# A change to a kernel

A Trainium2 kernel in Tile for eight cores. Each change is traced through the code before it is run; then its result is given, and at the end why.

## The inputs

From the reference program:

~~~python
kernel_name = 'mk_hybrid_d1_jaxref_r8_ee8180'
~~~

The reference program's inputs, by name, type and shape, before any split over the cores:

~~~text
L0_attn_a_x: bfloat16 [16, 256, 128]
L0_attn_a_Wq: bfloat16 [128, 128]
L0_attn_a_bq: bfloat16 [128]
L0_attn_a_Wk: bfloat16 [128, 128]
L0_attn_a_bk: bfloat16 [128]
L0_attn_a_Wv: bfloat16 [128, 128]
L0_attn_a_bv: bfloat16 [128]
L0_attn_a_Wp: bfloat16 [128, 128]
L0_attn_a_bp: bfloat16 [128]
L0_attn_b_Wq: bfloat16 [128, 128]
L0_attn_b_bq: bfloat16 [128]
L0_attn_b_Wk: bfloat16 [128, 128]
L0_attn_b_bk: bfloat16 [128]
L0_attn_b_Wv: bfloat16 [128, 128]
L0_attn_b_bv: bfloat16 [128]
L0_attn_b_Wo: bfloat16 [128, 128]
L0_attn_b_bo: bfloat16 [128]
L0_attn_b_rel_emb: bfloat16 [257, 8]
L0_ffn_gate_weight: bfloat16 [8, 128]
L0_ffn_w1: bfloat16 [8, 512, 128]
L0_ffn_b1: bfloat16 [8, 512]
L0_ffn_w2: bfloat16 [8, 128, 512]
L0_ffn_b2: bfloat16 [8, 128]
~~~

## The kernel

This version passes the check below.

~~~python
import contextlib
from statistics import NormalDist
import numpy as np
import ml_dtypes
import concourse.bass as bass
import concourse.tile as tile
from concourse import bass_isa, mybir
F32 = mybir.dt.float32
I32 = mybir.dt.int32
BF = mybir.dt.bfloat16
ALU = mybir.AluOpType
ACTF = mybir.ActivationFunctionType
AX = mybir.AxisListType
PEE = mybir.EngineType.PE
GROUP = [list(range(8))]
KTH = 4 * 128 * 6
NALL = 16 * 256 * 8
ROUNDS = 3
DAMP = 0.85
SAFE_ROUNDS = 16
EARLY, LATE = range(3), range(3, 8)
TOL = 12.0
SCALE = 8.0 ** -0.5
ZK = NormalDist().inv_cdf(KTH / NALL)
DENS = NALL * NormalDist().pdf(ZK)
def input_shard_spec():
    return {"L0_attn_a_x": (("core_a", "core_b", "hbm"), None, None)}
def _table(c):
    offs, o = {}, 0
    for k, v in c.items():
        offs[k] = (o, o + v.shape[1])
        o += v.shape[1]
    return np.concatenate([np.asarray(v, np.float32) for v in c.values()], axis=1).astype(ml_dtypes.bfloat16), offs
def _consts():
    p = np.arange(128)
    a = {"ident": np.eye(128), "maskp": (p[:, None] % 32) // 8 == np.arange(4)[None, :],
         "maskq": (p[:, None] % 64) // 8 == np.arange(8)[None, :], "maskt": 7 - (p[:, None] % 64) // 8 == np.arange(8)[None, :], "ones": np.ones((128, 128))}
    return _table(a)
def kernel(tc, ins, outs):
    nc = tc.nc
    V, S, G, PE, SY = nc.vector, nc.scalar, nc.gpsimd, nc.tensor, nc.sync
    out = outs[0]
    car, coff = _consts()
    I = {k[3:]: v for k, v in ins.items()}
    with contextlib.ExitStack() as outer:
        cp = outer.enter_context(tc.sbuf_pool(name="cp", bufs=1))
        pools = {}
        @contextlib.contextmanager
        def work_pools(tag):
            with contextlib.ExitStack() as es:
                pools["sb"] = es.enter_context(tc.sbuf_pool(name="sb" + tag, bufs=1))
                pools["wk"] = es.enter_context(tc.sbuf_pool(name="wk" + tag, bufs=2))
                pools["ps"] = es.enter_context(tc.psum_pool(name="ps" + tag, bufs=2))
                for k in range(2):
                    pools["bank%d" % k] = pools["ps"].tile([128, 512], F32, name="bank%d" % k, bufs=1)
                pools["n"], pools["c"] = 0, 256
                yield
        def K(shape, dt, name):
            return cp.tile(shape, dt, name=name)
        def T(shape, dt, name):
            return pools["sb"].tile(shape, dt, name=name)
        def big():
            return pools["ps"].tile([128, 1024], F32, tag="big", name="big", bufs=2)
        def acc():
            return pools["ps"].tile([128, 512], F32, tag="acc", name="acc", bufs=2)
        def sm(dt=F32):
            pools["n"] ^= 1
            t = pools["bank0"][:, pools["n"] * 256:pools["n"] * 256 + 256]
            return t if dt == F32 else t.bitcast(dt)
        def half():
            return pools["bank1"][:, 0:256]
        def small(n):
            c = pools["c"]
            pools["c"] = c + n
            assert c + n <= 512
            return pools["bank1"][:, c:c + n]
        def row(v):
            return v[:].rearrange("(o c) -> o c", o=1)
        fl = K([1, 1], I32, "fl")
        main = contextlib.ExitStack()
        main.enter_context(tc.block(schedule_with_timeline_sim=True))
        main.enter_context(work_pools(""))
        xb = K([128, 2, 2, 128], BF, "xb")
        SY.dma_start(out=xb[:].rearrange("p b i c -> p b (i c)"), in_=I["attn_a_x"][:, :, :].rearrange("b (p i) c -> p b (i c)", i=2))
        cst = K([128, car.shape[1]], BF, "cst")
        G.dma_start(out=cst[:], in_=nc.inline_tensor(car, name="ctab")[:, :])
        C = {k: cst[:, a:b] for k, (a, b) in coff.items()}
        ident = C["ident"]
        wa = T([128, 4, 128], BF, "wa")
        rowa = T([3, 128], BF, "rowa")
        for n, k in enumerate(["Wq", "Wk"]):
            SY.dma_start(out=wa[:, n], in_=I["attn_a_" + k][:, :])
        for n, k in enumerate(["bq", "bk", "bv"]):
            SY.dma_start(out=rowa[n:n + 1, :], in_=row(I["attn_a_" + k]))
        for n, k in enumerate(["Wv", "Wp"]):
            SY.dma_start(out=wa[:, 2 + n], in_=I["attn_a_" + k][:, :])
        prow = K([1, 2, 128], BF, "prow")
        SY.dma_start(out=prow[:, 0], in_=row(I["attn_a_bp"]))
        w1d = T([128, 1, 4096], BF, "w1d")
        SY.dma_start_transpose(out=w1d[:], in_=I["ffn_w1"][:, :, :].rearrange("e h d -> (e h) d"))
        w1b = T([128, 4096], BF, "w1b")
        wrow = nc.dram_tensor("w1_row", [1, 4096], BF)
        SY.dma_start(out=wrow[:, :], in_=w1d[0:1, 0, :])
        SY.dma_start(out=w1b[:], in_=wrow[:, :].broadcast_to([128, 4096]))
        gw = T([8, 128], BF, "gw")
        SY.dma_start(out=gw[:], in_=I["ffn_gate_weight"][:, :])
        rowb = T([3, 128], BF, "rowb")
        for n, k in enumerate(["bq", "bk", "bv"]):
            SY.dma_start(out=rowb[n:n + 1, :], in_=row(I["attn_b_" + k]))
        wb = T([128, 4, 128], BF, "wb")
        for n, k in enumerate(["Wq", "Wk", "Wv", "Wo"]):
            SY.dma_start(out=wb[:, n], in_=I["attn_b_" + k][:, :])
        rel = T([128, 3, 8], BF, "rel")
        V.memset(rel[:, 2], 0.0)
        SY.dma_start(out=rel[:, 0:2], in_=I["attn_b_rel_emb"][0:256, :].rearrange("(k p) d -> p k d", p=128))
        SY.dma_start(out=rel[0:1, 2], in_=I["attn_b_rel_emb"][256:257, :])
        w2T = K([128, 4, 1024], BF, "w2T")
        SY.dma_start_transpose(out=w2T[:], in_=I["ffn_w2"][:, :, :].rearrange("e d h -> (e d) h"))
        SY.dma_start(out=prow[:, 1], in_=row(I["attn_b_bo"]))
        b2r = K([8, 128], BF, "b2r")
        SY.dma_start(out=b2r[:], in_=I["ffn_b2"][:, :])
        S.preload_act_table_set("natural_log_exp_and_others")
        def rsqrt(out_ap, var_ap, nm):
            n = var_ap.shape[-1]
            v = T([128, n], F32, nm + "v")
            y = T([128, n], F32, nm + "y")
            h = T([128, n], F32, nm + "h")
            V.tensor_scalar(v[:], var_ap, 1e-5, None, ALU.add)
            V.tensor_scalar(y[:].bitcast(I32), v[:].bitcast(I32), -0.5, float(0x5F375A00), ALU.mult, ALU.add)
            for it in range(2):
                V.scalar_tensor_tensor(out=h[:], in0=y[:], scalar=-0.5, in1=y[:], op0=ALU.mult, op1=ALU.mult)
                V.tensor_tensor(out=h[:], in0=h[:], in1=v[:], op=ALU.mult)
                V.scalar_tensor_tensor(out=out_ap if it == 1 else y[:], in0=h[:], scalar=1.5, in1=y[:], op0=ALU.add, op1=ALU.mult)
        epst = K([128, 1], F32, "epst")
        V.memset(epst[:], 1e-5)
        def ln_stats(x, nm, on_act=False):
            st = T([128, 2, 6], F32, nm + "st")
            mv = T([128, 2, 2], F32, nm + "mv")
            rs = T([128, 2], F32, nm + "rs")
            for i in range(2):
                V.bn_stats(st[:, i], x[:, i])
            for i in range(2):
                V.bn_aggr(mv[:, i], st[:, i])
            if on_act:
                S.activation(rs[:], mv[:, :, 1], ACTF.Ln, bias=epst[:])
                S.activation(rs[:], rs[:], ACTF.Exp, scale=-0.5)
            else:
                rsqrt(rs[:], mv[:, :, 1], nm)
            return mv, rs
        def ln_apply(x, mv, rs, nm, aug=False, perm=False):
            xn = T([128, 2, 128], BF, nm + "xn")
            xnT = T([128, 256], BF, nm + "xnT")
            c0 = 1 if aug else 0
            if aug:
                G.memset(xn[:, :, 0:1], 1.0)
            t = sm(BF)
            for i in range(2):
                V.tensor_scalar(xn[:, i, c0:], x[:, i, c0:], mv[:, i, 0:1], rs[:, i:i + 1], ALU.subtract, ALU.mult)
                PE.transpose(t[:, i * 128:(i + 1) * 128], xn[:, i], ident)
            if perm:
                V.tensor_copy(xnT[:].rearrange("c (p i) -> c i p", i=2), t[:, 0:256].rearrange("c (i p) -> c i p", i=2))
            else:
                V.tensor_copy(xnT[:], t[:, 0:256])
            return xnT
        def layernorm(x, nm, perm=False, on_act=False):
            return ln_apply(x, *ln_stats(x, nm, on_act), nm, perm=perm)
        zst = K([128, 8], F32, "zst")
        zok = K([128, 8], F32, "zok")
        def minus_max(tiles, n):
            res = []
            for s_ap in tiles:
                c = pools["wk"].tile([128, n], F32, name="mmc", bufs=4)
                V.tensor_copy(c[:], s_ap)
                res.append(c)
            m = pools["wk"].tile([128, n], F32, name="mmm", bufs=2)
            V.tensor_tensor(out=m[:], in0=res[0][:], in1=res[1][:], op=ALU.max)
            ma = pools["wk"].tile([128, n], F32, name="mma", bufs=2)
            G.partition_all_reduce(ma[:], m[:], channels=128, reduce_op=bass_isa.ReduceOp.max)
            for c in res:
                V.tensor_tensor(out=c[:], in0=c[:], in1=ma[:], op=ALU.subtract)
            return res
        def finish_attn(y_ps, k, nm):
            yv = y_ps[:].rearrange("p (i h e) -> p i h e", i=2, h=16)
            rz = T([128, 2, 16], F32, nm + "rz")
            yn = T([128, 2, 128], BF, nm + "yn")
            V.reciprocal(rz[:], yv[:, :, :, 8])
            for i in range(2):
                V.tensor_tensor(out=yn[:, i].rearrange("p (h d) -> p h d", h=16), in0=yv[:, i, :, 0:8],
                                in1=rz[:, i].unsqueeze(2).broadcast_to([128, 16, 8]), op=ALU.mult)
            V.tensor_reduce(out=zst[:, 2 * k:2 * k + 1], in_=yv[:, :, :, 8], axis=AX.XY, op=ALU.max)
            V.tensor_reduce(out=zst[:, 2 * k + 1:2 * k + 2], in_=rz[:], axis=AX.XY, op=ALU.max)
            t = sm(BF)
            for i in range(2):
                PE.transpose(t[:, i * 128:(i + 1) * 128], yn[:, i], ident)
            return t
        def proj(yT, wT, prow_ap, x, nm):
            t = sm()
            PE.matmul(t[:, 0:256], lhsT=C["ones"][0:1, :], rhs=prow_ap.unsqueeze(1).broadcast_to([1, 2, 128]), start=True, stop=False)
            for i in range(2):
                PE.matmul(t[:, i * 128:(i + 1) * 128], lhsT=yT[:, i * 128:(i + 1) * 128], rhs=wT, start=False, stop=(i == 1))
            x2 = T([128, 2, 128], F32, nm)
            V.tensor_tensor(out=x2[:].rearrange("p a b -> p (a b)"), in0=t[:, 0:256], in1=x.rearrange("p a b -> p (a b)"), op=ALU.add)
            return x2
        sgn = T([128, 4, 128], BF, "sgn")
        alp = K([128, 4], F32, "alp")
        waT = K([128, 4, 128], BF, "waT")
        bca = K([128, 4], F32, "bca")
        am = K([128, 4], F32, "am")
        bm = K([128, 4], F32, "bm")
        def prep_qk():
            for n in range(2):
                S.activation(sgn[:, n], wa[:, n], ACTF.Sign)
                V.tensor_reduce(out=alp[:, n:n + 1], in_=wa[:, n], axis=AX.X, op=ALU.add, apply_absolute_value=True)
            V.tensor_scalar(alp[:, 0:2], alp[:, 0:2], 1.0 / 128, None, ALU.mult)
            t = sm(BF)
            for n in range(2):
                PE.transpose(t[:, n * 128:(n + 1) * 128], sgn[:, n], ident)
            S.copy(waT[:, 0:2].rearrange("p a b -> p (a b)"), t[:, 0:256])
            t = sm(BF)
            PE.transpose(t[:, 0:3], rowa[:], ident[0:3, 0:3])
            V.tensor_copy(bca[:, 0:3], t[:, 0:3])
            V.tensor_scalar(am[:], C["maskp"], alp[:, 1:2], None, ALU.mult)
            V.tensor_scalar(bm[:], C["maskp"], bca[:, 1:2], None, ALU.mult)
        def prep_vp():
            S.activation(sgn[:, 2:4], wa[:, 2:4], ACTF.Sign)
            V.tensor_reduce(out=alp[:, 2:4], in_=wa[:, 2:4], axis=AX.X, op=ALU.add, apply_absolute_value=True)
            V.tensor_scalar(alp[:, 2:4], alp[:, 2:4], 1.0 / 128, None, ALU.mult)
            V.tensor_scalar(sgn[:, 3], sgn[:, 3], alp[:, 3:4], None, ALU.mult)
            t = sm(BF)
            for n in range(2):
                PE.transpose(t[:, n * 128:(n + 1) * 128], sgn[:, 2 + n], ident)
            V.tensor_copy(waT[:, 2:4].rearrange("p a b -> p (a b)"), t[:, 0:256])
        A = {}
        def attn_a_qk(b, on_act):
            xnT = layernorm(xb[:, b], "la%d" % b, on_act=on_act)
            qT = T([128, 256], BF, "qTa%d" % b)
            km = T([128, 4, 256], BF, "kma%d" % b)
            t, t2 = sm(), half()
            PE.matmul(t[:, 0:256], lhsT=waT[:, 0], rhs=xnT[:], start=True, stop=True)
            PE.matmul(t2[:, 0:256], lhsT=waT[:, 1], rhs=xnT[:], start=True, stop=True)
            if on_act:
                S.activation(qT[:], t[:, 0:256], ACTF.Identity, bias=bca[:, 0:1], scale=alp[:, 0:1])
            else:
                V.tensor_scalar(qT[:], t[:, 0:256], alp[:, 0:1], bca[:, 0:1], ALU.mult, ALU.add)
            for p in range(4):
                V.tensor_scalar(km[:, p], t2[:, 0:256], am[:, p:p + 1], bm[:, p:p + 1], ALU.mult, ALU.add)
            A[b] = (xnT, qT, km)
        def attn_a_v(b):
            xnT, qT, km = A[b]
            A[b] = (qT, km, make_v(xnT, waT[:, 2], "vauga%d" % b))
        def make_v(xnT, wT, nm):
            vaug = T([128, 2, 16, 9], BF, nm)
            G.memset(vaug[:, :, :, 8:9], 1.0)
            t = acc()
            for i in range(2):
                PE.matmul(t[:, i * 128:(i + 1) * 128], lhsT=xnT[:, i * 128:(i + 1) * 128], rhs=wT, start=True, stop=True)
            V.tensor_copy(vaug[:, :, :, 0:8], t[:, 0:256].rearrange("p (i h d) -> p i h d", i=2, h=16))
            return vaug
        def attn_a_core(b, safe=False):
            qT, km, vaug = A[b]
            y_ps = acc()
            for p in range(4):
                for rr in range(2):
                    s_ps = big()
                    sv = s_ps[:].rearrange("p (r s t) -> p r s t", r=2, s=2)
                    for st in range(2):
                        for r2 in range(2):
                            r = rr * 2 + r2
                            PE.matmul(sv[:, r2, st], lhsT=km[32 * r:32 * r + 32, p, st * 128:st * 128 + 128],
                                      rhs=qT[32 * r:32 * r + 32, :], start=True, stop=True)
                    pt = pools["wk"].tile([128, 2, 2, 256], BF, name="pta", bufs=3)
                    if safe:
                        for r2 in range(2):
                            for st, c in enumerate(minus_max([sv[:, r2, st] for st in range(2)], 256)):
                                S.activation(pt[:, r2, st], c[:], ACTF.Exp, scale=SCALE)
                    else:
                        S.activation(pt[:].rearrange("p r s t -> p (r s t)"), s_ps[:], ACTF.Exp, scale=SCALE)
                    for r2 in range(2):
                        h = (rr * 2 + r2) * 4 + p
                        for tt in range(2):
                            o = y_ps[:, tt * 256 + h * 16:tt * 256 + h * 16 + 9]
                            for st in range(2):
                                PE.matmul(o, lhsT=pt[:, r2, st, tt * 128:tt * 128 + 128], rhs=vaug[:, st, h],
                                          start=(st == 0), stop=(st == 1))
            return y_ps
        def attn_a_out(b, y_ps):
            t = finish_attn(y_ps, b, "fa%d" % b)
            yT = T([128, 256], BF, "yTa%d" % b)
            V.tensor_scalar(yT[:], t[:, 0:256], alp[:, 2:3], bca[:, 2:3], ALU.mult, ALU.add)
            return proj(yT, waT[:, 3], prow[:, 0], xb[:, b], "x1_%d" % b)
        bcb = K([128, 3], F32, "bcb")
        wbT = K([128, 4, 128], BF, "wbT")
        gT = K([128, 8], F32, "gT")
        gtab = K([128, 504], BF, "gtab")
        w1T = K([128, 4096], BF, "w1T")
        def prep_f():
            gwa = T([8, 128], F32, "gwa")
            gm = T([8, 1], F32, "gm")
            V.tensor_reduce(out=gm[:], in_=gw[:], axis=AX.X, op=ALU.add)
            V.tensor_scalar(gm[:], gm[:], 1.0 / 128, None, ALU.mult)
            V.tensor_scalar(gwa[:], gw[:], gm[:], None, ALU.subtract)
            t = small(8)
            PE.transpose(t, gwa[:], identf[0:8, 0:8])
            V.tensor_copy(gT[:], t)
        def prep_w1():
            for q in range(4):
                c = slice(q * 1024, (q + 1) * 1024)
                V.tensor_tensor(out=w1T[:, c], in0=w1d[:, 0, c], in1=w1b[:, c], op=ALU.subtract)
            b1v = I["ffn_b1"][:, :].rearrange("(o e) h -> o (e h)", o=1)
            for q in range(2):
                SY.dma_start(out=w1T[0:1, q * 2048:(q + 1) * 2048], in_=b1v[:, q * 2048:(q + 1) * 2048])
        identf = K([128, 128], F32, "identf")
        G.tensor_copy(identf[:], ident)
        zrow = K([1, 512], BF, "zrow")
        G.memset(zrow[:], 0.0)
        mqf = K([128, 8], F32, "mqf")
        G.tensor_copy(mqf[:], C["maskq"])
        selq = K([128, 16, 64], BF, "selq")
        G.tensor_copy(selq[:].rearrange("p h (t d) -> p h t d", t=8), ident.rearrange("p (h d) -> p h d", h=16).unsqueeze(2).broadcast_to([128, 16, 8, 8]))
        def prep_b():
            t = sm(BF)
            for n in range(4):
                PE.transpose(t[:, n * 128:(n + 1) * 128], wb[:, n], ident)
            V.tensor_copy(wbT[:].rearrange("p a b -> p (a b)"), t[:, 0:512])
            t = sm(BF)
            PE.transpose(t[:, 0:3], rowb[:], ident[0:3, 0:3])
            V.tensor_copy(bcb[:], t[:, 0:3])
            t = sm(BF)
            R = T([8, 512], BF, "Rtab")
            for k in range(3):
                PE.transpose(t[0:8, k * 128:k * 128 + 128], rel[:, k], ident)
            V.tensor_copy(R[:, 128:385], t[0:8, 0:257])
            V.tensor_copy(R[:, 0:128], R[:, 128:129].broadcast_to([8, 128]))
            V.tensor_copy(R[:, 385:512], R[:, 384:385].broadcast_to([8, 127]))
            rd = nc.dram_tensor("rel_rows", [8, 512], BF)
            SY.dma_start(out=rd[:, :], in_=R[:])
            for r in range(2):
                SY.dma_start(out=gtab[64 * r:64 * r + 64, :], in_=bass.AP(rd, 1, [[1, 8], [512, 8], [1, 504]]))
        def attn_b_prep(b, x, on_act):
            xnT = layernorm(x[:], "lb%d" % b, perm=True, on_act=on_act)
            qT = T([128, 256], BF, "qTb%d" % b)
            kT = T([128, 256], BF, "kTb%d" % b)
            t, t2 = sm(), half()
            PE.matmul(t[:, 0:256], lhsT=wbT[:, 0], rhs=xnT[:], start=True, stop=True)
            PE.matmul(t2[:, 0:256], lhsT=wbT[:, 1], rhs=xnT[:], start=True, stop=True)
            V.tensor_scalar(qT[:], t[:, 0:256], bcb[:, 0:1], None, ALU.add)
            if on_act:
                S.activation(kT[:], t2[:, 0:256], ACTF.Identity, bias=bcb[:, 1:2])
            else:
                V.tensor_scalar(kT[:], t2[:, 0:256], bcb[:, 1:2], None, ALU.add)
            qm = T([128, 8, 256], BF, "qm%d" % b)
            qt = [T([128, 8, 8, 8], BF, "qt%d_%d" % (b, q)) for q in range(4)]
            for j in range(8):
                m = mqf[:, j:j + 1]
                if on_act and j % 3 == 0:
                    S.activation(qm[:, j], qT[:], ACTF.Copy, scale=m)
                else:
                    V.tensor_scalar(qm[:, j], qT[:], m, None, ALU.mult)
            for q in range(4):
                t = acc()
                for j in range(8):
                    for r in range(2):
                        PE.matmul(t[64 * r:64 * r + 64, j * 64:j * 64 + 64], lhsT=selq[:, 8 * r + j], rhs=qT[:, q * 64:q * 64 + 64], start=True, stop=True)
                V.tensor_tensor(out=qt[q][:], in0=t[:].rearrange("p (j a t) -> p j a t", j=8, a=8),
                                in1=C["maskt"].unsqueeze(1).unsqueeze(1).broadcast_to([128, 8, 8, 8]), op=ALU.mult)
            vaug = make_v(xnT, wbT[:, 2], "vaugb%d" % b)
            return kT, qm, qt, vaug
        def attn_b_core(b, kT, qm, qt, vaug, safe=False):
            P = pools["wk"].tile([128, 2, 16, 256], BF, name="ptb", bufs=2)
            Pv = P[:].rearrange("p s h (t i) -> p s h t i", i=2)
            def scores(st, g2):
                s_ps = big()
                sv = s_ps[:].rearrange("p (r j t) -> p r j t", r=2, j=8)
                for r in range(2):
                    PE.matmul(sv[:, r], lhsT=kT[64 * r:64 * r + 64, st * 128:st * 128 + 128], rhs=qm[64 * r:64 * r + 64, :, g2 * 64:g2 * 64 + 64], start=True, stop=False)
                for aa in range(8):
                    a = g2 * 8 + aa
                    u0 = st * 128 - 8 * a + 248
                    for r in range(2):
                        PE.matmul(sv[:, r, :, 8 * aa:8 * aa + 8], lhsT=gtab[64 * r:64 * r + 64, u0:u0 + 128],
                                  rhs=qt[g2][64 * r:64 * r + 64, :, aa], start=False, stop=(aa == 7))
                return s_ps
            def probs(st, g2, s_ap):
                S.activation(P[:, st, :, g2 * 64:g2 * 64 + 64], s_ap.rearrange("p (h t) -> p h t", h=16), ACTF.Exp, scale=SCALE)
            if safe:
                for g2 in range(4):
                    for st, c in enumerate(minus_max([scores(st, g2)[:] for st in range(2)], 1024)):
                        probs(st, g2, c[:])
            for st in range(2):
                for g2 in range(0 if safe else 4):
                    probs(st, g2, scores(st, g2)[:])
                if st == 0:
                    y_ps = acc()
                with tc.manual_schedule(engines={PEE}):
                    if st == 0:
                        PE.matmul(y_ps[:], lhsT=C["ones"][0:1, :], rhs=zrow[:], start=True, stop=False)
                    for tt in range(2):
                        for h in range(16):
                            PE.matmul(y_ps[:, tt * 256 + h * 16:tt * 256 + h * 16 + 9], lhsT=Pv[:, st, h, :, tt], rhs=vaug[:, st, h],
                                      start=False, stop=(st == 1 and tt == 1 and h == 15))
            return y_ps
        def attn_b_out(b, y_ps, x):
            t = finish_attn(y_ps, 2 + b, "fb%d" % b)
            yT = T([128, 256], BF, "yTb%d" % b)
            V.tensor_scalar(yT[:], t[:, 0:256], bcb[:, 2:3], None, ALU.add)
            return proj(yT, wbT[:, 3], prow[:, 1], x[:], "x3_%d" % b)
        onesf = K([128, 128], F32, "onesf")
        G.memset(onesf[:], 1.0)
        class FFN:
            def __init__(self, nm):
                self.nm = nm
                self.Aall = T([128, 2, 8, 17], F32, nm + "A")
                self.L = T([128, 2, 17], F32, nm + "L")
                G.memset(self.L[:, :, 16:17], 0.0)
                self.Y = T([128, 2, 8, 2, 128], BF, nm + "Y")
                self.xnT, self.x = [None, None], [None, None]
            def head(self, b, x, report=False):
                self.x[b] = x
                mv, rs = ln_stats(x[:], self.nm + "l%d" % b)
                t = sm()
                for i in range(2):
                    PE.transpose(t[:, i * 128:(i + 1) * 128], x[:, i], identf[:])
                xT = T([128, 256], F32, self.nm + "xT%d" % b)
                V.tensor_copy(xT[:], t[:, 0:256])
                tl = small(16)
                for i in range(2):
                    PE.matmul(tl[:, i * 8:i * 8 + 8], lhsT=xT[:, i * 128:(i + 1) * 128], rhs=gT[:], start=True, stop=True)
                V.tensor_tensor(out=self.L[:, b, 0:16].rearrange("p (i e) -> p i e", i=2), in0=tl.rearrange("p (i e) -> p i e", i=2),
                                in1=rs[:].unsqueeze(2).broadcast_to([128, 2, 8]), op=ALU.mult)
                if report:
                    V.tensor_scalar(zok[:], zst[:], 1e25, None, ALU.is_le, ALU.add, accum_out=self.L[:, b, 16:17])
                with tc.collective(replica_groups=GROUP, shared_outs=[self.Aall[:, b]], sems=1) as cc:
                    (recv,) = cc.sems
                    cc.remote_dma_broadcast_einops(self.Aall[:, b], self.L[:, b], remote_sem=recv, repeat="R p f -> S p R f")
                    cc.wait_inc(recv, 16, acquire=[self.Aall[:, b]])
                self.xnT[b] = ln_apply(x[:], mv, rs, self.nm + "l%d" % b, aug=True)
            def estimate(self):
                nm = self.nm
                Ah = self.Aall[:, 0:1, :, 0:16]
                Ac = T([128, 128], F32, nm + "Ac")
                V.tensor_copy(Ac[:].rearrange("p (r f) -> p r f", r=8), self.Aall[:, 0, :, 0:16])
                mo = T([128, 2], F32, nm + "mo")
                st = T([128, 6], F32, nm + "mst")
                mv = T([128, 2], F32, nm + "mmv")
                V.bn_stats(st[:], Ac[:])
                V.bn_aggr(mv[:], st[:])
                V.tensor_copy(mo[:, 0:1], mv[:, 0:1])
                V.scalar_tensor_tensor(out=mo[:, 1:2], in0=mv[:, 0:1], scalar=mv[:, 0:1], in1=mv[:, 1:2], op0=ALU.mult, op1=ALU.add)
                t = small(2)
                PE.matmul(t, lhsT=onesf[:], rhs=mo[:], start=True, stop=True)
                m = T([128, 2], F32, nm + "m")
                V.tensor_scalar(m[:], t, 1.0 / 128, None, ALU.mult)
                var = T([128, 1], F32, nm + "var")
                mm = T([128, 1], F32, nm + "mm")
                V.tensor_tensor(out=mm[:], in0=m[:, 0:1], in1=m[:, 0:1], op=ALU.mult)
                V.tensor_tensor(out=var[:], in0=m[:, 1:2], in1=mm[:], op=ALU.subtract)
                rs = T([128, 1], F32, nm + "srs")
                rsqrt(rs[:], var[:], nm + "s")
                sd = T([128, 1], F32, nm + "sd")
                V.tensor_tensor(out=sd[:], in0=rs[:], in1=var[:], op=ALU.mult)
                self.t0 = T([128, 3], F32, nm + "t0")
                self.ng = T([128, 2], F32, nm + "ng")
                V.scalar_tensor_tensor(out=self.t0[:, 0:1], in0=sd[:], scalar=ZK, in1=m[:, 0:1], op0=ALU.mult, op1=ALU.add)
                V.tensor_scalar(self.ng[:, 0:1], sd[:], -DAMP / DENS, None, ALU.mult)
                V.tensor_scalar(self.ng[:, 1:2], sd[:], -2.0 * DAMP / DENS, None, ALU.mult)
                for r in range(2):
                    self.newton(Ah, KTH // 256, self.ng[:, 1:2], self.t0[:, r:r + 1], self.t0[:, r + 1:r + 2])
            def below(self, src, k, ths):
                scr = pools["wk"].tile([128, 2, 8, 16], BF, name="scr")
                cn = pools["wk"].tile([128, len(ths)], BF, name="cn%d" % len(ths))
                with nc.allow_low_precision("integers up to 256 are exact in bf16"):
                    for n, th in enumerate(ths):
                        V.tensor_scalar(scr[:, 0:src.shape[1]], src, th, -k, ALU.is_lt, ALU.add, accum_out=cn[:, n:n + 1])
                t = small(len(ths))
                PE.matmul(t, lhsT=C["ones"], rhs=cn[:], start=True, stop=True)
                return t
            def newton(self, src, k, ng, t0, t1):
                c = self.below(src, k, [t0])
                V.scalar_tensor_tensor(out=t1, in0=c, scalar=ng, in1=t0, op0=ALU.mult, op1=ALU.add)
            def select(self):
                Af = self.Aall[:, :, :, 0:16]
                thr = T([128, ROUNDS], F32, self.nm + "thr")
                for r in range(ROUNDS):
                    self.newton(Af, KTH // 128, self.ng[:, 0:1], thr[:, r - 1:r] if r else self.t0[:, 2:3], thr[:, r:r + 1])
                self.gates(thr[:, ROUNDS - 1:ROUNDS])
            def gates(self, thr):
                self.thr = thr
                gt = self.gt = T([128, 32], F32, self.nm + "gt")
                V.scalar_tensor_tensor(out=gt[:].rearrange("p (b f) -> p b f", b=2), in0=self.L[:, :, 0:16], scalar=thr, in1=self.L[:, :, 0:16], op0=ALU.is_ge, op1=ALU.mult)
                self.gtT = T([8, 512], BF, self.nm + "gtT")
                for b in range(2):
                    t = half()
                    for i in range(2):
                        n = b * 2 + i
                        PE.transpose(t[0:8, i * 128:(i + 1) * 128], gt[:, n * 8:n * 8 + 8], identf[:])
                    V.tensor_copy(self.gtT[:, b * 256:b * 256 + 256], t[0:8, 0:256])
            def verify(self, ok):
                c = self.below(self.Aall[:, :, :, 0:16], KTH // 128, [self.thr])
                V.tensor_scalar(ok[:, 0:1], c[0:1, :], -1.0 - TOL, None, ALU.is_ge)
                V.tensor_scalar(ok[:, 1:2], c[0:1, :], -1.0 + TOL, None, ALU.is_le)
            def select_safe(self):
                nm = self.nm
                Af = self.Aall[:, :, :, 0:16]
                ab = T([128, 1], F32, nm + "ab")
                V.tensor_reduce(out=ab[:], in_=Af, axis=AX.XYZ, op=ALU.add, apply_absolute_value=True)
                t = sm()
                PE.matmul(t[:, 0:1], lhsT=onesf[:], rhs=ab[:], start=True, stop=True)
                lo = T([128, SAFE_ROUNDS + 1], F32, nm + "lo")
                wq = T([128, SAFE_ROUNDS], F32, nm + "wq")
                V.tensor_scalar(lo[:, 0:1], t[:, 0:1], -1.0001 / KTH, None, ALU.mult)
                W = 1.0001 / KTH + 1.0001 / (NALL - KTH + 1)
                for r in range(SAFE_ROUNDS):
                    V.tensor_scalar(wq[:, r:r + 1], t[:, 0:1], W * 4.0 ** -(r + 1), None, ALU.mult)
                for r in range(SAFE_ROUNDS):
                    th = pools["wk"].tile([128, 3], F32, name="th")
                    nn = pools["wk"].tile([128, 1], F32, name="nn")
                    s3 = pools["wk"].tile([128, 3], F32, name="s3")
                    for j in range(3):
                        V.tensor_scalar(th[:, j:j + 1], wq[:, r:r + 1], float(j + 1), lo[:, r:r + 1], ALU.mult, ALU.add)
                    c = self.below(Af, KTH // 128, [th[:, j:j + 1] for j in range(3)])
                    V.tensor_scalar(s3[:], c, -0.5, None, ALU.is_lt, ALU.add, accum_out=nn[:])
                    V.scalar_tensor_tensor(out=lo[:, r + 1:r + 2], in0=nn[:], scalar=wq[:, r:r + 1], in1=lo[:, r:r + 1], op0=ALU.mult, op1=ALU.add)
                self.gates(lo[:, SAFE_ROUNDS:SAFE_ROUNDS + 1])
            def experts(self, b, es, dst=None, src=None, out=None):
                for e in es:
                    h_ps = big()
                    for j in range(4):
                        PE.matmul(h_ps[:, j * 256:j * 256 + 256], lhsT=w1T[:, e * 512 + j * 128:e * 512 + j * 128 + 128], rhs=self.xnT[b][:], start=True, stop=True)
                    ht = pools["wk"].tile([128, 4, 256], BF, name="ht", bufs=4)
                    self.last = S.activation(ht[:].rearrange("p a b -> p (a b)"), h_ps[:], ACTF.Gelu_apprx_tanh)
                    y_ps = acc()
                    for i in range(2):
                        yi = y_ps[:, i * 128:i * 128 + 128]
                        for j in range(4):
                            PE.matmul(yi, lhsT=ht[:, j, i * 128:i * 128 + 128], rhs=w2T[:, j, e * 128:e * 128 + 128], start=(j == 0), stop=(j == 3))
                        if dst is not None:
                            g = self.gt[:, b * 16 + i * 8 + e:b * 16 + i * 8 + e + 1]
                            o = out if out is not None and e == es[-1] else dst
                            a = src if src is not None and e == es[0] else dst
                            V.scalar_tensor_tensor(out=o[:, i], in0=yi, scalar=g, in1=a[:, i], op0=ALU.mult, op1=ALU.add)
                    if dst is None:
                        V.tensor_copy(self.Y[:, b, e], y_ps[:, 0:256].rearrange("p (i d) -> p i d", i=2))
            def gate(self, b, es, dst, src):
                D = T([128, 2, 8, 128], BF, self.nm + "D%d" % b)
                t = sm()
                for i in range(2):
                    ti = t[:, i * 128:i * 128 + 128]
                    PE.matmul(ti, lhsT=self.gtT[:, (b * 2 + i) * 128:(b * 2 + i + 1) * 128], rhs=b2r[:], start=True, stop=False)
                    for e in es:
                        g = self.gt[:, b * 16 + i * 8 + e:b * 16 + i * 8 + e + 1]
                        (G if e == 7 else V).tensor_scalar(D[:, i, e], ident, g, None, ALU.mult)
                    for e in es:
                        PE.matmul(ti, lhsT=D[:, i, e], rhs=self.Y[:, b, e, i], start=False, stop=(e == es[-1]))
                V.tensor_tensor(out=dst, in0=t[:, 0:256].rearrange("p (i d) -> p i d", i=2), in1=src, op=ALU.add)
        def store(b, ob):
            ev = T([128, 8, 256], BF, "ev%d" % b)
            with tc.collective(replica_groups=GROUP, shared_outs=[ev[:]], sems=1) as cc:
                (recv,) = cc.sems
                cc.remote_dma_broadcast_einops(ev[:], ob[:].rearrange("p a b -> p (a b)"), remote_sem=recv, repeat="R p f -> S p R f")
                cc.wait_inc(recv, 16, acquire=[ev[:]])
            SY.dma_start(out=out[:, :, :].rearrange("(r b) (p i) c -> b p r (i c)", b=2, i=2)[b], in_=ev[:])
        def flag():
            ok = T([1, 5], F32, "ok")
            for n, f in enumerate((f1, f2)):
                f.verify(ok[:, 2 * n:2 * n + 2])
            zs = T([128, 8], F32, "zs")
            zc = T([128, 1], F32, "zc")
            V.tensor_scalar(zs[:], f2.Aall[:, 1, :, 16], 8.0, None, ALU.is_ge, ALU.add, accum_out=zc[:])
            t = small(1)
            PE.matmul(t, lhsT=onesf[:], rhs=zc[:], start=True, stop=True)
            V.tensor_scalar(ok[:, 4:5], t[0:1, :], 1024.0, None, ALU.is_ge)
            m = T([1, 1], F32, "okm")
            V.tensor_reduce(out=m[:], in_=ok[:], axis=AX.X, op=ALU.min)
            V.tensor_scalar(fl[:], m[:], 0.5, None, ALU.is_lt)
        f1, f2 = FFN("f1"), FFN("f2")
        prep_qk()
        attn_a_qk(0, True)
        prep_vp()
        attn_a_v(0)
        y = attn_a_core(0)
        attn_a_qk(1, False)
        attn_a_v(1)
        prep_f()
        prep_w1()
        x10 = attn_a_out(0, y)
        prep_b()
        f1.head(0, x10)
        y = attn_a_core(1)
        f1.estimate()
        x11 = attn_a_out(1, y)
        f1.head(1, x11)
        f1.select()
        x2 = [T([128, 2, 128], F32, "x2_%d" % b) for b in range(2)]
        f1.experts(0, range(8))
        f1.experts(1, EARLY)
        f1.gate(0, range(8), x2[0][:], x10[:])
        f1.experts(1, LATE[:2], x2[1][:], src=x11[:])
        f1.gate(1, EARLY, x2[1][:], x2[1][:])
        f1.experts(1, LATE[2:], x2[1][:])
        with tc.issue_after(f1.last.ins):
            S.preload_act_table_set("natural_log_exp_and_others")
        pb0 = attn_b_prep(0, x2[0], False)
        y = attn_b_core(0, *pb0)
        pb1 = attn_b_prep(1, x2[1], False)
        x30 = attn_b_out(0, y, x2[0])
        f2.head(0, x30)
        y = attn_b_core(1, *pb1)
        f2.estimate()
        x31 = attn_b_out(1, y, x2[1])
        f2.head(1, x31, report=True)
        f2.select()
        flag()
        f2.experts(0, range(8))
        f2.experts(1, EARLY)
        obs = [T([128, 2, 128], BF, "ob%d" % b) for b in range(2)]
        f2.gate(0, range(8), obs[0][:], x30[:])
        store(0, obs[0])
        o1 = T([128, 2, 128], F32, "o1")
        f2.experts(1, LATE[:2], o1[:], src=x31[:])
        f2.gate(1, EARLY, o1[:], o1[:])
        f2.experts(1, LATE[2:], o1[:], out=obs[1][:])
        store(1, obs[1])
        main.close()
        def run_safe():
            def ffn(nm, x, dst):
                f = FFN(nm)
                for b in range(2):
                    f.head(b, x[b])
                f.select_safe()
                for b in range(2):
                    f.experts(b, range(8))
                    f.gate(b, range(8), dst[b][:], x[b][:])
            x = []
            for b in range(2):
                attn_a_qk(b, True)
                attn_a_v(b)
                x.append(attn_a_out(b, attn_a_core(b, True)))
            x2 = [T([128, 2, 128], F32, "x2_%d" % b) for b in range(2)]
            ffn("f1", x, x2)
            x = [attn_b_out(b, attn_b_core(b, *attn_b_prep(b, x2[b], True), safe=True), x2[b]) for b in range(2)]
            obs = [T([128, 2, 128], BF, "ob%d" % b) for b in range(2)]
            ffn("f2", x, obs)
            for b in range(2):
                store(b, obs[b])
        v = nc.values_load(fl[0:1, 0:1], min_val=0, max_val=1)
        with tc.If(v != 0):
            with work_pools("s"):
                run_safe()
~~~

## The check

Each version is built for the chip and then run in the instruction-level simulator with its race detector on. The run must end, and the outputs must be finite and agree with the reference within bounds. A version can fail by a data race, a semaphore race, a deadlock, NaN or inf, wrong values, a read of memory that it has not written, or a refusal by the build. The simulator fills memory that was never written with NaN and refuses most reads of bytes that still belong to an earlier tile. Tile gives a tile its slot at its first write; tiles of one tag take their slots in the order in which the code first writes them, while other ready work may be reordered; a deadlock over slots is found when the kernel is built. The race detector takes semaphore waits and drains, with what follows from them, as order. Queue order serves between TensorE's matmuls and transposes, except in the row-tile case below; on another engine it does not order a compute instruction's write after an earlier compute instruction's read, whatever the distance. It also counts as data races, when nothing orders them, two engines on one PSUM bank and 32-partition quadrant, reads included; two matmuls from different row tiles of one tiling mode into one bank and quadrant; and two Pool instructions in which different Q7 cores both read or both write the same 16 partitions, the cores being counted from each operand's start partition. A wait on an engine's compute instruction covers its earlier compute instructions. Most reads of SBUF or PSUM bytes last written under another tensor's name are refused, padding included.

## Change 1, to the kernel above

~~~diff
--- before.py
+++ after.py
@@ -121,16 +121,7 @@
         SY.dma_start(out=b2r[:], in_=I["ffn_b2"][:, :])
         S.preload_act_table_set("natural_log_exp_and_others")
         def rsqrt(out_ap, var_ap, nm):
-            n = var_ap.shape[-1]
-            v = T([128, n], F32, nm + "v")
-            y = T([128, n], F32, nm + "y")
-            h = T([128, n], F32, nm + "h")
-            V.tensor_scalar(v[:], var_ap, 1e-5, None, ALU.add)
-            V.tensor_scalar(y[:].bitcast(I32), v[:].bitcast(I32), -0.5, float(0x5F375A00), ALU.mult, ALU.add)
-            for it in range(2):
-                V.scalar_tensor_tensor(out=h[:], in0=y[:], scalar=-0.5, in1=y[:], op0=ALU.mult, op1=ALU.mult)
-                V.tensor_tensor(out=h[:], in0=h[:], in1=v[:], op=ALU.mult)
-                V.scalar_tensor_tensor(out=out_ap if it == 1 else y[:], in0=h[:], scalar=1.5, in1=y[:], op0=ALU.add, op1=ALU.mult)
+            G.tensor_scalar(out_ap, var_ap, 1e-5, -0.5, ALU.add, ALU.pow)
         epst = K([128, 1], F32, "epst")
         V.memset(epst[:], 1e-5)
         def ln_stats(x, nm, on_act=False):
~~~

### Trace

1. The diff has one hunk, inside `rsqrt`. It removes three scratch tiles per call (`nm + "v"`, `nm + "y"`, `nm + "h"`, each `[128, n]` F32 in the `sb` pool) and nine VectorE instructions. It adds one Pool instruction, `G.tensor_scalar(out_ap, var_ap, 1e-5, -0.5, ALU.add, ALU.pow)`. No PSUM bank, explicit semaphore or collective is altered.

2. Callers. `ln_stats` calls `rsqrt(rs[:], mv[:, :, 1], nm)` when `on_act` is false: in `attn_a_qk(1, False)`, `attn_b_prep(0/1, ..., False)` and each `FFN.head`. `estimate` calls `rsqrt(rs[:], var[:], nm + "s")`. In the safe branch `on_act` is True for the layernorms, yet `head` still takes the Pool path.

3. Memory legality. Could an operand lie in PSUM, which the Trainium skill's PSUM page closes to GpSimd? `mv` is `T([128, 2, 2], F32, ...)`, `rs` is `T([128, 2], F32, ...)`, `var` is `T([128, 1], F32, ...)`; `T` allocates from `pools["sb"]`, an `sbuf_pool`. In `estimate`, `var` is computed from `m`, which is itself an SBUF evacuation of `t`. All operands are SBUF.

4. Shapes. `mv[:, :, 1]` is 128 partitions by 2 elements with step 2 floats (8 bytes); `rs[:]` is 128 by 2, step 1. In `estimate` both are `[128, 1]`. Counts match: 2 and 2, 1 and 1. Starts are multiples of 4 bytes.

5. Opcode. Does Pool accept `tensor_scalar` with two immediates? The kernel's gate line `(G if e == 7 else V).tensor_scalar(D[:, i, e], ident, g, None, ALU.mult)` shows the instruction on Pool, though with mult and a pointer scalar. `ALU.pow` on Pool is not shown by any printed line, and the Trainium skill does not say which ALU ops Pool's software implements. The operation is an arithmetic fp32 one, and both immediates fit the positions already used, such as `V.tensor_scalar(v[:], var_ap, 1e-5, None, ALU.add)`. A residual chance of refusal stays on pow alone.

6. Values. Old: v = var + 1e-5, a bit-trick seed, then two steps y <- (1.5 - 0.5·y²·v)·y, approximating v^-0.5 with sign positive. New: (var + 1e-5)^-0.5, in the order op0 then op1. For var = 1 both give about 0.999995. Two Newton steps from that seed leave an error near 5e-6, so a closer result moves the thresholds negligibly. In `estimate`, `sd = rs * var` keeps its meaning, and `t0` and `ng` follow it.

7. NaN. Pow of a non-positive base would give NaN. `bn_aggr` variance is nonnegative, and 1e-5 lifts it. In `estimate`, var = E[x²] − mean² over logits from 128 partitions by 128 values; cancellation could go negative only for a spread tiny against the mean. `gwa` subtracts each expert row's mean, and `x` tokens vary, so var stays clearly positive. The old seed likewise needed a positive v.

8. Ordering. The Pool op reads `mv` after VectorE's `bn_aggr`, and VectorE reads `rs` in `ln_apply` or in the `self.L` product. Both are cross-engine dependencies on tiles, which Tile tracks and covers with semaphores. `main` is a `tc.block`, not a critical section; the only `manual_schedule` names PE. Does a Pool neighbour share bytes? `G.memset(xn[:, :, 0:1], 1.0)` writes `xn`, another tile; `G.tensor_scalar(D...)` writes `D`. Operands start at partition 0 on 128 partitions, so each Q7 core reads and writes its own 16 rows, with no two cores on the same partitions.

9. Deadlock. Could Pool stall behind a collective? `head` runs `ln_stats` before the broadcast, whose payload `self.L` depends on `rs`; the Pool op therefore comes before its own collective. For b = 1, `rs` in `estimate` depends on `Aall[:, 0]`, whose b = 0 collective was sent from data already produced on every core. No cycle appears; every core runs the same program.

10. Slots. The removed names had bufs=1 in `sb`; the new line adds no tile. Nothing else names `nm + "v"`, `"y"` or `"h"`. `rs` names are unchanged: `f1srs` for `estimate`, `f1l0rs` for `head`. In the safe pools those of `head` are first written by the Pool op, before any read.

11. Activation tables. No ScalarE instruction is added, so the preload order is untouched.

12. Forecast: the version should pass. The riskiest new access is Pool's write of `rs[:]` read by VectorE as a pointer scalar `rs[:, i:i + 1]`; Tile's tracked dependency on that tile orders it. The remaining doubt is pow's acceptance on Pool.

Verdict before the run: it passes the check (chance of passing: 83 in 100).

### Result

The version was refused by the build.

~~~text
AssertionError: tensor_scalar on nc.gpsimd: op0=add and op1=pow must each be one of bypass, add, subtract, mult, max, min, is_equal, is_gt, is_ge, is_le, is_lt, the Pool engine's TENSOR_SCALAR op set (neuron-cc: NCC_IXCG966 "Instruction engine check failed (Pool)"; a bit-vector op pair is a Vector-engine-only form there, NCC_IBIR766). not_equal and the bit-vector ops run on nc.vector.tensor_scalar; divide, pow, mod and abs_max on neither engine's tensor_scalar
~~~

## Trying a fix

Step 5 located it: the message refuses op1=pow in `G.tensor_scalar(out_ap, var_ap, 1e-5, -0.5, ALU.add, ALU.pow)`, and neither engine's tensor_scalar takes pow. A repair needs another scratch-free root off VectorE; the printed `on_act` Ln and Exp pair supplies one.

~~~diff
--- before.py
+++ after.py
@@ -122,5 +122,6 @@
         S.preload_act_table_set("natural_log_exp_and_others")
         def rsqrt(out_ap, var_ap, nm):
-            G.tensor_scalar(out_ap, var_ap, 1e-5, -0.5, ALU.add, ALU.pow)
+            S.activation(out_ap, var_ap, ACTF.Ln, bias=epst[:])
+            S.activation(out_ap, out_ap, ACTF.Exp, scale=-0.5)
         epst = K([128, 1], F32, "epst")
         V.memset(epst[:], 1e-5)
~~~

Exp(-0.5 * Ln(var + 1e-5)) equals the wanted power, and both calls have the form that the passing kernel uses. `epst` is written before any call of `rsqrt`, and no tile is added. Tile orders ScalarE against VectorE on `rs`. The remaining risks are Ln and Exp falling among the Gelu activations, where a table load must be placed, and a small change of the gate logits near the threshold. Chance of passing: 88 in 100.

The patched version passed the check.

The run confirms that the refusal is gone and that the outputs stay within the bounds; the patched version was not run on a chip. It does not test the ScalarE pair alone in each caller. The patch cures the fault, and the root stays off VectorE without scratch tiles. It gives up the single instruction and its place on Pool: both branches of `ln_stats` now use Ln and Exp on ScalarE.

## Why change 1 failed

The rule comes from the message: each op of a `tensor_scalar` must belong to the set that its engine accepts in that form, and for this Pool instruction the build checks it as it constructs the instruction. Before the change `rsqrt` stayed within it: its two `V.tensor_scalar` calls used only `ALU.add` and `ALU.mult`, and the Newton steps supplied the root.

On a chip. The build refuses this version, so no program exists and nothing reaches a chip.

The trace in hindsight. Step 5 named the right doubt but weighed it too lightly. It observed that "`ALU.pow` on Pool is not shown by any printed line", yet kept only "a residual chance of refusal", and step 12 forecast a pass. The step leaned on `ALU.mult` in the gate line and on the positions of the immediates, neither of which supports pow as an op.

No printed line states the op set; the message supplied it. What the printed code did offer was a warning: the kernel before the change used pow nowhere and built the reciprocal root from a bit trick and two Newton steps, or from `ACTF.Ln` and `ACTF.Exp`. That called for a larger doubt, though it is no proof.

Step 1 miscounts: the removed lines issue eight VectorE instructions per call, two `tensor_scalar` and three in each of two loop passes, not nine. The outcome does not turn on it.

Step 7 says that pow of a non-positive base would give NaN; that fits a negative base, but zero to the power -0.5 is infinity. The outcome does not turn on it either. The remarks in steps 7 to 11 about values, order and slots were not run for this version, which never became a program. The patched version does not test them for Pool either, since it computes the root on ScalarE.

To carry over. When a change brings an ALU op into an engine's instruction form, check that op against that form's set on that engine: pow is refused in `tensor_scalar` on Pool and on VectorE alike.
